# A change to a kernel

A Trainium2 kernel in raw Bass. Each change is traced through the code before it is run; then its result is given, and at the end why.

## The kernel

This version passes the check below. Parts that the changes do not touch are left out, as marked.

~~~python
from contextlib import ExitStack
import concourse.bass as bass
from concourse import mybir
ALU = mybir.AluOpType
ACT = mybir.ActivationFunctionType
AX_X = mybir.AxisListType.X
F32 = mybir.dt.float32
F32R = mybir.dt.float32r
BF16 = mybir.dt.bfloat16
I32 = mybir.dt.int32
P = 128
TPS = 4
ST = TPS * P
EPS = 1e-5
QB = 16
TWO22 = 4194304.0
TIE = 1.0 - 2.0 ** -24
HALF_STEP = 1.5 * TWO22
NO_SIGN = 0x7FFFFFFF
def at_least(eng, sem, value):
    if isinstance(value, int) and value <= 0:
        return
    eng.wait_ge(sem, value)
def capped(value, top):
    return min(value, top) if isinstance(value, int) else value
def block_kernel(nc, x, W_in, conv_w, conv_b, W_xproj, D_skip, W_out, w_gate, w_up, w_down, out):
    B, L, DM = x.shape
    DI = W_in.shape[1] // 2
    NS = (W_xproj.shape[1] - 1) // 2
    NX = W_xproj.shape[1]
    KC = conv_w.shape[2]
    FF = w_gate.shape[0]
    KM = DM // P
    NB = DI // P
    SPS = L // ST
    NSUP = B * SPS
    NT = NSUP * TPS
    FC = FF // P
    FR = FF - FC * P
    H3 = 3 * NS
    QX = DM // QB
    QH = FF // QB
# ... lines 43 to 46 left out
    with ExitStack() as ctx:
        def sb(name, shape, dt=F32):
            return ctx.enter_context(nc.sbuf_tensor(name, shape, dt))
        def sem(name):
            return ctx.enter_context(nc.semaphore(name))
# ... lines 52 to 55 left out
        wd_hi = sb("wd_hi", [P, FC + 1, DM], F32R)
        wd_lo = sb("wd_lo", [P, FC + 1, DM], F32R)
        wout = sb("wout", [P, NB, DM])
        wxp = sb("wxp", [P, NB, NX])
# ... lines 60 to 62 left out
        ident = sb("ident", [P, P])
# ... lines 64 to 72 left out
        xps = sb("xps", [P, KC - 1 + ST])
        hist = sb("hist", [P, NB, KC - 1])
        acc = sb("acc", [P, ST])
        xcs = sb("xcs", [P, 2, ST])
# ... lines 77 to 94 left out
        xqT = sb("xqT", [P, 2 * KM, P], F32R)
# ... lines 96 to 98 left out
        hqT = sb("hqT", [P, 2 * (FC + 1), P], F32R)
# ... lines 100 to 106 left out
        pgu = ctx.enter_context(nc.psum_tensor("pgu", [P, 3 * 512], F32))
        pa = ctx.enter_context(nc.psum_tensor("pa", [P, 512], F32))
        pb = ctx.enter_context(nc.psum_tensor("pb", [P, 512], F32))
        pc = ctx.enter_context(nc.psum_tensor("pc", [P, 512], F32))
        pd = ctx.enter_context(nc.psum_tensor("pd", [P, 512], F32))
        pe_ = ctx.enter_context(nc.psum_tensor("pe_", [P, 512], F32))
# ... lines 113 to 126 left out
        xt_l = sem("xt_l")
        xp_pe = sem("xp_pe")
        xp_copied = sem("xp_copied")
        hist_set = sem("hist_set")
        tap_done = sem("tap_done")
        conv = sem("conv")
        xc_ready = sem("xc_ready")
        xc_saved = [sem("xc_saved0"), sem("xc_saved1")]
        xct_pe = sem("xct_pe")
        xct_copied = sem("xct_copied")
        ssm_pe = sem("ssm_pe")
        ssm_added = sem("ssm_added")
# ... lines 139 to 146 left out
        h_added = sem("h_added")
        h_link = sem("h_link")
        h_ready = sem("h_ready")
        ct_pe = sem("ct_pe")
        ct_ready = sem("ct_ready")
        y_pe = sem("y_pe")
        yd_done = sem("yd_done")
# ... lines 154 to 156 left out
        r_done = sem("r_done")
# ... lines 158 to 166 left out
        xq_pe = sem("xq_pe")
        xqT_hi = sem("xqT_hi")
# ... lines 169 to 176 left out
        hqT_hi = sem("hqT_hi")
        hqT_lo = sem("hqT_lo")
        dn_pe = sem("dn_pe")
# ... lines 180 to 187 left out
        NWEIGHTS = 11
        flat_sz = szr[:, :, :, :].rearrange("p a b c -> p (a b c)")
        flat_xc = xcr[:, :, :, :].rearrange("p a b c -> p (a b c)")
        GW = (FC + 1) * DM
# ... lines 192 to 199 left out
        def blocks(ap):
            return ap.rearrange("p (n k) -> p n k", k=QB)
        def spread(ap):
            return ap.unsqueeze(2).broadcast_to([P, ap.shape[1], QB])
# ... lines 204 to 218 left out
        def wait_apart(eng, *waits):
            waits = [(sm, v if isinstance(v, int) else eng.to_reg(v)) for sm, v in waits
                     if not (isinstance(v, int) and v <= 0)]
            eng.wait_ge(id_ready, 2)
            for sm, v in waits:
                eng.wait_ge(sm, v)
        def exists(number, top=NT):
            return not isinstance(number, int) or 0 <= number < top
        def ring_place(s, j):
            if j > 0:
                return j - 1, s
            return NB - 1, ((s + SPS - 1) % SPS if isinstance(s, int) else s - 1)
        def late_y(j, s):
            return j == 0 and isinstance(s, int) and s == 0
        def tail_here(j, s, sg):
            return exists(sg - 1, NSUP) and j == (0 if late_y(0, s) else 1)
        block = ctx.enter_context(nc.Block())
        @block.sync
        def _(q):
            q.dma_start(raw_in.rearrange("p (k n) -> p k n", k=KM),
                        W_in.rearrange("(k p) n -> p k n", p=P)).then_inc(w_landed, 16)
            for raw, w in ((raw_g, w_gate), (raw_u, w_up)):
                v = raw.rearrange("p (c k) -> p c k", c=FC + 1)
                q.dma_start(v[:, 0:FC, :], w[0:FC * P, :].rearrange("(c p) k -> p c k", p=P))\
                    .then_inc(w_landed, 16)
                q.dma_start(v[0:FR, FC, :], w[FC * P:FF, :]).then_inc(w_landed, 16)
            q.dma_start(raw_d.rearrange("p (m k) -> p m k", m=KM),
                        w_down.rearrange("(m p) k -> p m k", p=P)).then_inc(w_landed, 16)
            q.dma_start(wout[:, :, :], W_out.rearrange("(c p) n -> p c n", p=P)).then_inc(w_landed, 16)
            q.dma_start(wxp[:, :, :], W_xproj.rearrange("(c p) n -> p c n", p=P)).then_inc(w_landed, 16)
            q.dma_start(cw[:, :, :], conv_w.rearrange("(c p) a k -> p c (a k)", p=P)).then_inc(w_landed, 16)
            with nc.allow_non_contiguous_dma(reason="512 values, once"):
# ... lines 251 to 253 left out
            def body(i, sg, b, s):
                for j in range(TPS):
                    u, w = 4 * sg + j, 4 * i + j
                    v, to, tz = u - 1, w - 4, w - 8
                    if exists(to + 1):
                        at_least(q, r_done, to)
                        q.dma_start(xres[:, (j + 1) % 2, :], xtile[to + 1])\
                            .then_inc(xres_landed[(j + 1) % 2], 16)
                    if j == 1 and exists(sg, NSUP) and not (isinstance(sg, int) and sg == NSUP - 1):
                        q.wait_ge(xt_pe, 2 * sg + 2)
                        q.dma_start(xin[:, :, :], xf[sg + 1]).then_inc(xin_landed, 16)
                    if exists(v):
                        jb, sb_ = ring_place(s, j)
                        wait_apart(q, (xc_ready, v + 1), (yd_done, w))
                        q.dma_start(xcr[:, jb, sb_, :], xcs[:, jb % 2, :]).then_inc(xc_saved[jb % 2], 16)
                    if exists(tz):
                        q.wait_ge(out_ready, tz + 1)
                        q.dma_start(of[tz], outb[:, j % 2, :]).then_inc(out_saved[j % 2], 16)
            walk(body, q.Fori, last=2)
            for k in range(2):
                q.wait_ge(out_saved[k], 16 * (NT // 2))
        @block.gpsimd
        def _(pool):
            pool.memset(ident[:, :], 0.0).then_inc(id_zero, 1)
            pool.wait_ge(id_zero, 1)
            pool.affine_select(out=ident[:, :], in_=ident[:, :], compare_op=ALU.not_equal, fill=1.0,
# ... lines 280 to 286 left out
            def gate(i, j, s, w):
                pool.wait_ge(yd_done, w + 1)
                pool.wait_ge(z_ready, w + 1)
                pool.tensor_tensor(g[:, s % 2, j, :], g[:, s % 2, j, :], szr[:, j, s, :], ALU.mult)\
                    .then_inc(g_ready, 1)
            def body(i, sg, b, s):
                for j in range(TPS):
                    u, w = 4 * sg + j, 4 * i + j
                    v, to, tx, tg, td, tz = u - 1, w - 4, w - 5, w - 6, w - 7, w - 8
                    p1, p2 = exists(sg, NSUP), exists(i, NSUP)
                    if p2 and not late_y(j, s):
                        gate(i, j, s, w)
                    if exists(tx):
                        pool.wait_ge(xq_link, 6 * tx + 6)
                        at_least(pool, xq_pe, tx)
                        pool.tensor_tensor(blocks(xqs[:, :]), blocks(xnq[:, :]), spread(qsx[:, 1, :]),
                                           ALU.mult).then_inc(xprod_done, 1)
                    if j == 0 and exists(v):
                        st = sg - 1
                        wait_apart(pool, (ssm_added, 4 * st + 4), (ct_pe, st))
                        c_in = ssm[:, :, 1 + NS:NX]
                        c2 = ccat[:, :, :].rearrange("p t (a n) -> p t a n", a=3)
                        pool.tensor_copy(c2[:, :, 0, :].bitcast(F32R), c_in)
                        pool.tensor_copy(c2[:, :, 2, :].bitcast(F32R), c_in).then_inc(cc_hi, 1)
                        pool.wait_ge(cc_hi, st + 1)
                        pool.tensor_tensor(c2[:, :, 1, :].bitcast(F32R), c_in, c2[:, :, 0, :], ALU.subtract)\
                            .then_inc(cc_ready, 1)
                    if exists(to):
                        wait_apart(pool, (mv1_done, to + 1), (r1_ready, to))
                        pool.tensor_scalar(rs1[:, :], mv1[:, 1:2], EPS, None, ALU.add).then_inc(rs1_eps, 1)
                        pool.wait_ge(rs1_eps, to + 1)
                        pool.tensor_tensor(rs1[:, :], rs1[:, :], nhalf[:, :], ALU.pow).then_inc(rs1_done, 1)
                        wait_apart(pool, (rs1_done, to + 1))
                        pool.tensor_scalar(nm1[:, :], mv1[:, 0:1], rs1[:, :], -1.0, ALU.mult, ALU.mult)\
                            .then_inc(nm1_done, 1)
                    if p1:
                        wait_apart(pool, (conv, 3 * u))
                        if isinstance(s, int) and s == 0:
                            pool.memset(xps[:, 0:KC - 1], 0.0).then_inc(hist_set, 1)
                        else:
                            pool.tensor_copy(xps[:, 0:KC - 1], hist[:, j, :]).then_inc(hist_set, 1)
                        wait_apart(pool, (hist_set, u + 1), (xp_copied, u + 1), (xc_ready, u))
                        pool.tensor_copy(hist[:, j, :], xps[:, ST:ST + KC - 1])
                        pool.tensor_scalar(acc[:, :], xps[:, KC - 1:KC - 1 + ST], cw[:, j, KC - 1:KC],
                                           cb[:, j:j + 1], ALU.mult, ALU.add).then_inc(tap_done, 1)
                    if exists(tg):
                        pool.wait_ge(hq_link, 6 * tg + 6)
                        pool.tensor_tensor(blocks(hbuf[:, FF:2 * FF]), blocks(hnq[:, :]),
                                           spread(qsh[:, 1, :]), ALU.mult).then_inc(hprod_done, 1)
                    if exists(td):
                        wait_apart(pool, (mv2_done, td + 1), (out_ready, td))
                        pool.tensor_scalar(rs2[:, :], mv2[:, 1:2], EPS, None, ALU.add).then_inc(rs2_eps, 1)
                        pool.wait_ge(rs2_eps, td + 1)
                        pool.tensor_tensor(rs2[:, :], rs2[:, :], nhalf[:, :], ALU.pow).then_inc(rs2_done, 1)
                        wait_apart(pool, (rs2_done, td + 1))
                        pool.tensor_scalar(nm2[:, :], mv2[:, 0:1], rs2[:, :], -1.0, ALU.mult, ALU.mult)\
                            .then_inc(nm2_done, 1)
                    if p2 and late_y(j, s):
                        gate(i, j, s, w)
            walk(body, pool.Fori)
        def weight_groups():
            groups = []
            for n, base in ((0, 0), (1, FF)):
                for k in range(KM):
                    rows = [(c, P if c < FC else FR) for c in range(FC + 1)]
                    for part in (rows[0:4], rows[4:]):
                        pieces = [(quant_w[n][0:m, c * DM + k * P:c * DM + (k + 1) * P], m)
                                  for c, m in part]
                        width = sum(m for _, m in part)
                        lo = base + part[0][0] * P
                        groups.append((P, pieces, wgu_hi[:, k, lo:lo + width], wgu_lo[:, k, lo:lo + width]))
            for c in range(FC + 1):
                m = P if c < FC else FR
                pieces = [(quant_w[2][:, h * FF + c * P:h * FF + c * P + m], P) for h in range(KM)]
                groups.append((m, pieces, wd_hi[0:m, c, :], wd_lo[0:m, c, :]))
            return groups
        W_GROUPS = weight_groups()
        W_NEEDS = [1] * 4 + [2] * 4 + [3] * (FC + 1)
        @block.tensor
        def _(pe):
            pe.wait_ge(id_ready, 2)
            for n, (rows, pieces, _, _) in enumerate(W_GROUPS):
                bank = (pa, pb)[n % 2]
                pe.wait_ge(wq_ready, W_NEEDS[n])
                at_least(pe, wt_lo, n - 1)
                at = 0
                for src, m in pieces:
                    mm = pe.transpose(bank[0:rows, at:at + m], src, ident[0:src.shape[0], 0:src.shape[0]])
                    at += m
                mm.then_inc(wt_pe, 1)
            pe.wait_ge(wt_lo, len(W_GROUPS))
            pe.wait_ge(win_l, 1)
            pe.wait_ge(w_landed, 16 * NWEIGHTS)
            def split_product(bank, n, pairs):
                for m, (lhsT, rhs) in enumerate(pairs):
                    mm = pe.matmul(bank, lhsT, rhs, start=(m == 0), stop=(m == len(pairs) - 1))
                return mm
            def y_product(j, s, b, i, w, ssm_before):
                wait_apart(pe, (h_ready, b + 1), (ct_ready, i + 1), (yd_done, w), (ssm_added, ssm_before))
                pe.matmul(pc[:, :], hcat[:, j * P:(j + 1) * P], ctr[:, s, :], start=True, stop=True)\
                    .then_inc(y_pe, 1)
            def projection(bank, cols):
                return split_product(bank, ST, [(win_hi[:, k, cols], xt_hi[:, k, :]) for k in range(KM)]
                                     + [(win_hi[:, k, cols], xt_lo[:, k, :]) for k in range(KM)]
                                     + [(win_lo[:, k, cols], xt_hi[:, k, :]) for k in range(KM)])
            def z_product(j, s, u, sg):
                at_least(pe, z_ready, u)
                if j == 0:
                    pe.wait_ge(xt_l, 2 * sg + 2)
                projection(pb[:, :], slice(DI + j * P, DI + (j + 1) * P)).then_inc(z_pe, 1)
            def partial_state(sg, y_before, xp_before, xct_before):
                pe.wait_ge(dB_ready, sg)
                pe.wait_ge(xct_copied, 4 * sg)
                pe.wait_ge(ssm_added, 4 * sg)
                at_least(pe, yd_done, y_before)
                for t in range(TPS):
                    mm = pe.matmul(pc[0:H3, :], dB[:, t, :], xct[:, t, :],
                                   start=(t == 0), stop=(t == TPS - 1))
                mm.then_inc(h_pe, 1)
                wait_apart(pe, (cc_ready, sg), (xp_copied, xp_before), (xct_copied, xct_before))
                for t in range(TPS):
                    mm = pe.transpose(pa[0:H3, t * P:(t + 1) * P], ccat[:, t, :], ident[:, :])
                mm.then_inc(ct_pe, 1)
            def output_projection(i, j, s, to, td):
                pe.wait_ge(g_ready, 4 * i)
                at_least(pe, hqT_hi, 2 * td + 2)
                at_least(pe, hqT_lo, 2 * td + 2)
                at_least(pe, r_done, to)
                for c in range(NB):
                    mm = pe.matmul(pd[:, 0:DM], g[:, (s + 1) % 2, c, j * P:(j + 1) * P],
                                   wout[:, c, :], start=(c == 0), stop=(c == NB - 1))
                mm.then_inc(o_pe, 1)
            def transposed_x(td, tx):
                pe.wait_ge(xprod_done, tx + 1)
                at_least(pe, hqT_hi, 2 * td + 1)
                at_least(pe, hqT_lo, 2 * td + 1)
                at_least(pe, xqT_lo, tx)
                for c in range(KM):
                    mm = pe.transpose(pe_[:, c * P:(c + 1) * P], xqs[:, c * P:(c + 1) * P], ident[:, :])
                mm.then_inc(xq_pe, 1)
            def body(i, sg, b, s):
                for j in range(TPS):
                    u, w = 4 * sg + j, 4 * i + j
                    v, to, tx, tg, td, tz = u - 1, w - 4, w - 5, w - 6, w - 7, w - 8
                    p1, p2 = exists(sg, NSUP), exists(i, NSUP)
                    jb = (j - 1) % NB
                    if j == 0 and p1:
                        pe.wait_ge(xin_landed, 16 * (sg + 1))
                        at_least(pe, xp_copied, u)
                        at_least(pe, z_ready, u)
                        for k in range(KM):
                            for t in range(TPS):
                                mm = pe.transpose((pa, pb)[k][:, t * P:(t + 1) * P],
                                                  xin[:, t, k * P:(k + 1) * P], ident[:, :])
                            mm.then_inc(xt_pe, 1)
                    if p2 and not late_y(j, s):
                        y_product(j, s, b, i, w, capped(v, NT))
                    if exists(tg):
                        pe.wait_ge(xqT_hi, tg + 1)
                        pe.wait_ge(xqT_lo, tg + 1)
                        at_least(pe, h_done, tg)
                        for lo in range(0, 2 * FF, 512):
                            hi_ = min(lo + 512, 2 * FF)
                            pairs = [(xqT[:, k, :], wgu_hi[:, k, lo:hi_]) for k in range(KM)] \
                                + [(xqT[:, k, :], wgu_lo[:, k, lo:hi_]) for k in range(KM)] \
                                + [(xqT[:, KM + k, :], wgu_hi[:, k, lo:hi_]) for k in range(KM)]
                            mm = split_product(pgu[:, lo:hi_], hi_ - lo, pairs)
                        mm.then_inc(gu_pe, 1)
                    if exists(td):
                        pe.wait_ge(hprod_done, td + 1)
                        at_least(pe, xqT_hi, capped(tx, NT))
                        at_least(pe, xqT_lo, capped(tx, NT))
                        for n in range(4):
                            mm = pe.transpose(pe_[:, n * P:(n + 1) * P],
                                              hbuf[:, FF + n * P:FF + (n + 1) * P], ident[:, :])
                        mm.then_inc(hq_pe, 1)
                        at_least(pe, r_done, capped(to, NT))
                        at_least(pe, r2_done, td)
                        for n in range(4, FC + 1):
                            mm = pe.transpose(pd[:, (n - 4) * P:(n - 3) * P],
                                              hbuf[:, FF + n * P:FF + (n + 1) * P], ident[:, :])
                        mm.then_inc(hq_pe, 1)
                    if not late_y(j, s) and p1:
                        z_product(j, s, u, sg)
                    if j == 1 and exists(to):
                        output_projection(i, j, s, to, td)
                    if j == 1 and exists(tx):
                        transposed_x(td, tx)
                    if j == 1 and tail_here(j, s, sg):
                        partial_state(sg, w + 1, u, v)
                    if exists(v):
                        pe.wait_ge(xc_ready, v + 1)
                        if j == 1:
                            at_least(pe, ct_ready, sg)
                        pe.wait_ge(xp_copied, v + 1)
                        if j == 0 and p1:
                            pe.wait_ge(xt_l, 2 * sg + 1)
                        for t in range(TPS):
                            mm = pe.transpose(pa[:, t * P:(t + 1) * P], xcs[:, jb % 2, t * P:(t + 1) * P],
                                              ident[:, :])
                        mm.then_inc(xct_pe, 1)
                        at_least(pe, yd_done, w if late_y(j, s) else w + 1)
                        at_least(pe, ssm_added, v)
                        if j == 1:
                            at_least(pe, h_added, sg)
                        for t in range(TPS):
                            mm = pe.matmul(pc[:, t * NX:(t + 1) * NX], xcs[:, jb % 2, t * P:(t + 1) * P],
                                           wxp[:, jb, :], start=True, stop=True)
                        mm.then_inc(ssm_pe, 1)
                    if j != 1 and exists(tx):
                        transposed_x(td, tx)
                    if j != 1 and exists(to):
                        output_projection(i, j, s, to, td)
                    if p1:
                        if j == 0:
                            pe.wait_ge(xt_l, 2 * sg + 2)
                        at_least(pe, xct_copied, u)
                        projection(pa[:, :], slice(j * P, (j + 1) * P)).then_inc(xp_pe, 1)
                    if exists(td):
                        pe.wait_ge(hqT_hi, 2 * td + 2)
                        pe.wait_ge(hqT_lo, 2 * td + 2)
                        pe.wait_ge(r_done, capped(to + 1, NT))
                        pairs = []
                        for c in range(FC + 1):
                            m_ = P if c < FC else FR
                            pairs += [(hqT[0:m_, c, :], wd_hi[0:m_, c, :]),
                                      (hqT[0:m_, c, :], wd_lo[0:m_, c, :]),
                                      (hqT[0:m_, FC + 1 + c, :], wd_hi[0:m_, c, :])]
                        split_product(pd[:, 0:DM], DM, pairs).then_inc(dn_pe, 1)
                    if j == 0 and tail_here(j, s, sg):
                        partial_state(sg, w, u + 1 if p1 else u, u)
                    if p2 and late_y(j, s):
                        y_product(j, s, b, i, w, u)
                    if late_y(j, s) and p1:
                        z_product(j, s, u, sg)
            walk(body, pe.Fori)
        @block.scalar
        def _(act):
            act.wait_ge(w_landed, 16 * NWEIGHTS)
            act.activation(win_hi[:, :, :].rearrange("p k n -> p (k n)"), raw_in, ACT.Copy).then_inc(win_h, 1)
            for n, (rows, pieces, hi, _) in enumerate(W_GROUPS):
                act.wait_ge(wt_pe, n + 1)
                act.activation(hi, (pa, pb)[n % 2][0:rows, 0:hi.shape[1]], ACT.Copy).then_inc(wt_hi, 1)
            def silu_table():
                act.activation(warm[:, :], ident[:, 0:1], ACT.Silu)
            def silu_z(i, j, s, u, w):
                act.wait_ge(z_pe, u + 1)
                if exists(i, NSUP):
                    act.wait_ge(g_ready, w + 1)
                act.activation(szr[:, j, s, :], pb[:, :], ACT.Silu).then_inc(z_ready, 1)
            def xc_copy(j, jb, v):
                act.wait_ge(xct_pe, v + 1)
                act.activation(xct[:, :, jb * P:(jb + 1) * P],
                               pa[:, :].rearrange("p (t n) -> p t n", t=TPS), ACT.Copy)\
                    .then_inc(xct_copied, 1)
            def c_copy(j, s, sg):
                act.wait_ge(ct_pe, sg)
                act.activation(ctr[:, ring_place(s, 0)[1], :], pa[0:H3, :], ACT.Copy).then_inc(ct_ready, 1)
            def softplus(sg):
                st = sg - 1
                act.wait_ge(ssm_added, 4 * st + 4)
                at_least(act, d_ready, st)
                act.activation(sp[:, 0, :], ssm[:, :, 0], ACT.Abs).then_inc(sp_link, 1)
                act.wait_ge(sp_link, 3 * st + 1)
                act.activation(sp[:, 1, :], sp[:, 0, :], ACT.Exp, scale=-1.0).then_inc(sp_link, 1)
                act.wait_ge(sp_link, 3 * st + 2)
                act.activation(sp[:, 2, :], sp[:, 1, :], ACT.Ln, bias=1.0).then_inc(sp_link, 1)
            def body(i, sg, b, s):
                for j in range(TPS):
                    u, w = 4 * sg + j, 4 * i + j
                    v, to, tx, tg, td, tz = u - 1, w - 4, w - 5, w - 6, w - 7, w - 8
                    p1 = exists(sg, NSUP)
                    jb = (j - 1) % NB
                    if j == 0 and p1:
                        for k in range(KM):
                            act.wait_ge(xt_pe, 2 * sg + k + 1)
                            act.activation(xt_hi[:, k, :], (pa, pb)[k][:, :], ACT.Copy).then_inc(xt_h, 1)
                    if exists(td):
                        act.wait_ge(hq_pe, 2 * td + 1)
                        act.activation(hqT[:, 0:4, :], pe_[:, :].rearrange("p (c n) -> p c n", c=4), ACT.Copy)\
                            .then_inc(hqT_hi, 1)
                        act.wait_ge(hq_pe, 2 * td + 2)
                        act.activation(hqT[:, 4:6, :], pd[:, 0:2 * P].rearrange("p (c n) -> p c n", c=2),
                                       ACT.Copy).then_inc(hqT_hi, 1)
                    if exists(tg):
                        act.wait_ge(gu_pe, tg + 1)
                        at_least(act, hq_link, 6 * tg)
                        act.activation(hbuf[:, 0:FF], pgu[:, 0:FF], ACT.Silu).then_inc(sg_ready, 1)
                    if exists(tx):
                        act.wait_ge(xq_link, 6 * tx + 4)
                        act.activation(xbig[:, :], xv[:, :], ACT.Abs, scale=TWO22).then_inc(xbig_ready, 1)
                    if exists(v):
                        act.wait_ge(conv, 3 * v + 3)
                        at_least(act, ssm_pe, v - 1)
                        at_least(act, xc_saved[jb % 2], 16 * (2 * (sg - (1 if j == 0 else 0)) + jb // 2))
                        act.activation(xcs[:, jb % 2, :], acc[:, :], ACT.Silu).then_inc(xc_ready, 1)
                    if exists(tz):
                        act.wait_ge(nm2_done, tz + 1)
                        at_least(act, out_saved[j % 2], 16 * (2 * i + j // 2 - 4))
                        act.activation(outb[:, j % 2, :], r2[:, :], ACT.Identity, bias=nm2[:, :],
                                       scale=rs2[:, :]).then_inc(out_ready, 1)
                    if j != 1 and exists(v):
                        xc_copy(j, jb, v)
                    if exists(tx):
                        act.wait_ge(xq_pe, tx + 1)
                        act.activation(xqT[:, 0:KM, :], pe_[:, 0:DM].rearrange("p (c n) -> p c n", c=KM), ACT.Copy)\
                            .then_inc(xqT_hi, 1)
                    if j == 0 and exists(v) and late_y(j, s):
                        softplus(sg)
                    if not late_y(j, s) and p1:
                        silu_z(i, j, s, u, w)
                    if exists(tg):
                        act.wait_ge(hq_link, 6 * tg + 4)
                        act.activation(hbuf[:, 0:FF], hbuf[:, FF:2 * FF], ACT.Abs, scale=TWO22)\
                            .then_inc(hbig_ready, 1)
                    if j == 1 and tail_here(j, s, sg):
                        c_copy(j, s, sg)
                    if j == 1 and exists(v):
                        xc_copy(j, jb, v)
                    if p1:
                        act.wait_ge(xp_pe, u + 1)
                        at_least(act, conv, 3 * u)
                        at_least(act, tap_done, u)
                        act.activation(xps[:, KC - 1:KC - 1 + ST], pa[:, :], ACT.Copy).then_inc(xp_copied, 1)
                    if j == 0 and tail_here(j, s, sg):
                        c_copy(j, s, sg)
                    if late_y(j, s) and p1:
                        silu_z(i, j, s, u, w)
                    if exists(to):
                        act.wait_ge(nm1_done, to + 1)
                        act.activation(r1[:, j, :], r1[:, j, :], ACT.Identity, bias=nm1[:, :], scale=rs1[:, :])\
                            .then_inc(r1_ready, 1)
                    if j == 0 and exists(v) and not late_y(j, s):
                        softplus(sg)
                        silu_table()
            walk(body, act.Fori)
        @block.vector
        def _(dve):
            def q_absmax(src, small):
                return dve.tensor_reduce(small[0], blocks(src), AX_X, ALU.max, apply_absolute_value=True)
            def q_scale(small):
                return dve.tensor_scalar(small[1], small[0], 1.0 / 6.0, 1e-12, ALU.mult, ALU.max)
            def q_inverse(small):
                return dve.reciprocal(small[2], small[1])
            def q_divide(src, small, v):
                return dve.scalar_tensor_tensor(blocks(v), blocks(src), -TIE, spread(small[2]),
                                                ALU.mult, ALU.mult)
            def q_add(v, big):
                return dve.scalar_tensor_tensor(v, big, HALF_STEP, v, ALU.max, ALU.add)
            def q_take(v, big, q):
                return dve.scalar_tensor_tensor(q, big, HALF_STEP, v, ALU.max, ALU.subtract)
            dve.memset(raw_g[FR:P, FC * DM:GW], 0.0)
            dve.memset(raw_u[FR:P, FC * DM:GW], 0.0).then_inc(w_zero, 1)
            dve.memset(hacc[:, :], 0.0).then_inc(w_zero, 1)
            dve.memset(hbuf[:, 2 * FF:FF + (FC + 1) * P], 0.0).then_inc(w_zero, 1)
            dve.wait_ge(w_landed, 16 * NWEIGHTS)
            dve.wait_ge(w_zero, 3)
            count = [0]
            def wlink(ins):
                count[0] += 1
                ins.then_inc(wq_link, 1)
                dve.wait_ge(wq_link, count[0])
# ... lines 649 to 668 left out
            def y_skip(i, j, s, w):
                dve.wait_ge(y_pe, w + 1)
                dve.wait_ge(xc_saved[j % 2], 16 * (2 * i + j // 2 + 1))
                at_least(dve, o_pe, 4 * i - 4)
                dve.scalar_tensor_tensor(g[:, s % 2, j, :], xcr[:, j, s, :], dsk[:, j:j + 1], pc[:, :],
                                         ALU.mult, ALU.add).then_inc(yd_done, 1)
            def delta_b(sg):
                st = sg - 1
                dve.wait_ge(sp_link, 3 * st + 3)
                dve.scalar_tensor_tensor(delta[:, :], ssm[:, :, 0], 0.0, sp[:, 2, :],
                                         ALU.max, ALU.add).then_inc(d_ready, 1)
                dve.wait_ge(d_ready, st + 1)
                at_least(dve, h_pe, st)
                dve.tensor_tensor(
                    dB[:, :, :].rearrange("p t (a n) -> p t a n", a=3),
                    ssm[:, :, 1:1 + NS].unsqueeze(2).broadcast_to([P, TPS, 3, NS]),
                    delta[:, :].unsqueeze(2).unsqueeze(3).broadcast_to([P, TPS, 3, NS]),
                    ALU.mult).then_inc(dB_ready, 1)
            def add_state(sg, s, b):
                st = sg - 1
                dve.wait_ge(h_pe, st + 1)
                at_least(dve, h_added, st)
                dve.tensor_tensor(hacc[:, :], hacc[:, :], pc[0:H3, :], ALU.add).then_inc(h_added, 1)
                if isinstance(s, int) and s == 0:
                    dve.wait_ge(h_added, st + 1)
                    dve.tensor_scalar(hcat[:, :], hacc[:, :], 1.0 / L, None, ALU.mult)\
                        .then_inc(h_link, 1)
                    dve.wait_ge(h_link, 2 * b + 1)
                    dve.scalar_tensor_tensor(hcat[2 * NS:H3, :], hacc[2 * NS:H3, :], 1.0 / L,
                                             hcat[2 * NS:H3, :], ALU.mult, ALU.subtract)\
                        .then_inc(h_link, 1)
                    dve.wait_ge(h_link, 2 * b + 2)
                    dve.memset(hacc[:, :], 0.0).then_inc(h_ready, 1)
                    dve.wait_ge(h_ready, b + 1)
            def add_projection(j, v, sg):
                dve.wait_ge(ssm_pe, v + 1)
                view = pc[:, 0:TPS * NX].rearrange("p (t n) -> p t n", t=TPS)
                if j == 1:
                    at_least(dve, dB_ready, sg)
                    at_least(dve, cc_ready, sg)
                    dve.tensor_copy(ssm[:, :, :], view).then_inc(ssm_added, 1)
                else:
                    dve.wait_ge(ssm_added, v)
                    dve.tensor_tensor(ssm[:, :, :], ssm[:, :, :], view, ALU.add).then_inc(ssm_added, 1)
            def body(i, sg, b, s):
                for j in range(TPS):
# ... lines 715 to 719 left out
                    def tap(k):
                        if not exists(v):
                            return
                        if k == 0:
                            dve.wait_ge(tap_done, v + 1)
                        else:
                            dve.wait_ge(conv, 3 * v + k)
                        dve.scalar_tensor_tensor(acc[:, :], xps[:, k:k + ST], cw[:, jb, k:k + 1], acc[:, :],
                                                 ALU.mult, ALU.add).then_inc(conv, 1)
                    if j == 0 and p1:
                        for k in range(KM):
                            dve.wait_ge(xt_h, 2 * sg + k + 1)
                            dve.tensor_tensor(xt_lo[:, k, :], (pa, pb)[k][:, :], xt_hi[:, k, :],
                                              ALU.subtract).then_inc(xt_l, 1)
                    if p2 and not late_y(j, s):
                        y_skip(i, j, s, w)
# ... lines 736 to 750 left out
                    if exists(td):
                        dve.wait_ge(hqT_hi, 2 * td + 1)
                        dve.tensor_tensor(hqT[:, FC + 1:FC + 5, :], pe_[:, :].rearrange("p (c n) -> p c n", c=4),
                                          hqT[:, 0:4, :], ALU.subtract).then_inc(hqT_lo, 1)
                        dve.wait_ge(hqT_hi, 2 * td + 2)
                        dve.tensor_tensor(hqT[:, FC + 5:FC + 7, :],
                                          pd[:, 0:2 * P].rearrange("p (c n) -> p c n", c=2),
                                          hqT[:, 4:6, :], ALU.subtract).then_inc(hqT_lo, 1)
                    if exists(tx):
                        dve.wait_ge(xbig_ready, tx + 1)
                        q_add(xv[:, :], xbig[:, :]).then_inc(xq_link, 1)
                        dve.wait_ge(xq_link, 6 * tx + 5)
                        q_take(xv[:, :], xbig[:, :], xnq[:, :]).then_inc(xq_link, 1)
                    if j == 1 and tail_here(j, s, sg):
                        delta_b(sg)
                    if exists(tg):
# ... lines 767 to 769 left out
                    if j != 1 and exists(v):
                        add_projection(j, v, sg)
                    if exists(tg):
                        dve.wait_ge(h_done, tg + 1)
                        q_absmax(h, small_h).then_inc(hq_link, 1)
                    if exists(to):
                        dve.wait_ge(o_pe, to + 1)
                        dve.wait_ge(xres_landed[j % 2], 16 * (2 * i + j // 2 - 1))
                        dve.tensor_tensor(r1[:, j, :], pd[:, 0:DM], xres[:, j % 2, :], ALU.add)\
                            .then_inc(r_done, 1)
                    if exists(tg):
                        at_least(dve, hprod_done, tg)
                        dve.wait_ge(hq_link, 6 * tg + 1)
                        q_scale(small_h).then_inc(hq_link, 1)
                    if exists(to):
                        wait_apart(dve, (r_done, to + 1))
                        dve.bn_stats(st1[:, :], r1[:, j, :]).then_inc(st1_done, 1)
                    if exists(tg):
                        dve.wait_ge(hq_link, 6 * tg + 2)
                        q_inverse(small_h).then_inc(hq_link, 1)
                    if exists(to):
                        wait_apart(dve, (st1_done, to + 1), (r1_ready, to))
                        dve.bn_aggr(mv1[:, :], st1[:, :]).then_inc(mv1_done, 1)
                    if exists(tg):
                        dve.wait_ge(hq_link, 6 * tg + 3)
                        q_divide(h, small_h, h).then_inc(hq_link, 1)
                    if exists(tx):
                        dve.wait_ge(xqT_hi, tx + 1)
                        dve.tensor_tensor(xqT[:, KM:2 * KM, :], pe_[:, 0:DM].rearrange("p (c n) -> p c n", c=KM),
                                          xqT[:, 0:KM, :], ALU.subtract).then_inc(xqT_lo, 1)
                    if exists(tg):
                        dve.wait_ge(hbig_ready, tg + 1)
                        q_add(h, hbuf[:, 0:FF]).then_inc(hq_link, 1)
                        dve.wait_ge(hq_link, 6 * tg + 5)
                        q_take(h, hbuf[:, 0:FF], hnq[:, :]).then_inc(hq_link, 1)
                    if j == 1 and tail_here(j, s, sg):
                        add_state(sg, s, b)
                    if j == 1 and exists(v):
                        add_projection(j, v, sg)
                    if j == 0 and tail_here(j, s, sg):
                        delta_b(sg)
                    if exists(td):
                        dve.wait_ge(dn_pe, td + 1)
                        at_least(dve, out_ready, td)
                        dve.tensor_tensor(r2[:, :], pd[:, 0:DM], r1[:, (j - 3) % TPS, :], ALU.add)\
                            .then_inc(r2_done, 1)
                        dve.wait_ge(r2_done, td + 1)
                        dve.bn_stats(st2[:, :], r2[:, :]).then_inc(st2_done, 1)
                        wait_apart(dve, (st2_done, td + 1))
                        dve.bn_aggr(mv2[:, :], st2[:, :]).then_inc(mv2_done, 1)
                    if j == 0 and tail_here(j, s, sg):
                        add_state(sg, s, b)
                    if p2 and late_y(j, s):
                        y_skip(i, j, s, w)
            walk(body, dve.Fori)
_INS = ['L0_attn_x', 'L0_attn_W_in', 'L0_attn_conv_w', 'L0_attn_conv_b', 'L0_attn_W_xproj', 'L0_attn_D',
        'L0_attn_W_out', 'L0_ffn_w_gate', 'L0_ffn_w_up', 'L0_ffn_w_down']
def kernel(**inputs):
    import numpy as _np
    import concourse.bacc as _bacc
    from concourse import mybir as _mybir
    from concourse.bass_utils import run_bass_kernel_spmd as _run
    nc = _bacc.Bacc("TRN2", target_bir_lowering=False, num_devices=1)
    arrays, args = {}, []
    for name in _INS:
        a = _np.ascontiguousarray(inputs[name])
        arrays[f"in_{name}_dram"] = a
        args.append(nc.dram_tensor(f"in_{name}_dram", a.shape, _mybir.dt.from_np(a.dtype), kind="ExternalInput").ap())
    shape = inputs['L0_attn_x'].shape
    args.append(nc.dram_tensor("out_0_dram", shape, _mybir.dt.float32, kind="ExternalOutput").ap())
# ... lines 840 to 843 left out
~~~

## The check

Each version is built for the chip and then run in the instruction-level simulator with its race detector on. The run must end, and the outputs must be finite and agree with the reference within bounds. A version can fail by a data race, a semaphore race, a deadlock, NaN or inf, wrong values, a read of memory that it has not written, or a refusal by the build. The simulator fills memory that was never written with NaN and refuses most reads of bytes that still belong to an earlier tile.

## Change 1, to the kernel above

~~~diff
--- before.py
+++ after.py
@@ -394,7 +394,7 @@
                 if j == 0:
                     pe.wait_ge(xt_l, 2 * sg + 2)
                 projection(pb[:, :], slice(DI + j * P, DI + (j + 1) * P)).then_inc(z_pe, 1)
-            def partial_state(sg, y_before, xp_before, xct_before):
+            def partial_state(sg, y_before):
                 pe.wait_ge(dB_ready, sg)
                 pe.wait_ge(xct_copied, 4 * sg)
                 pe.wait_ge(ssm_added, 4 * sg)
@@ -403,6 +403,7 @@
                     mm = pe.matmul(pc[0:H3, :], dB[:, t, :], xct[:, t, :],
                                    start=(t == 0), stop=(t == TPS - 1))
                 mm.then_inc(h_pe, 1)
+            def transposed_c(sg, xp_before, xct_before):
                 wait_apart(pe, (cc_ready, sg), (xp_copied, xp_before), (xct_copied, xct_before))
                 for t in range(TPS):
                     mm = pe.transpose(pa[0:H3, t * P:(t + 1) * P], ccat[:, t, :], ident[:, :])
@@ -424,6 +425,37 @@
                 for c in range(KM):
                     mm = pe.transpose(pe_[:, c * P:(c + 1) * P], xqs[:, c * P:(c + 1) * P], ident[:, :])
                 mm.then_inc(xq_pe, 1)
+            def transposed_conv(j, jb, sg, u, v, p1):
+                pe.wait_ge(xc_ready, v + 1)
+                if p1:
+                    pe.wait_ge(xp_copied, u + 1)
+                if j == 1:
+                    at_least(pe, ct_ready, sg)
+                for t in range(TPS):
+                    mm = pe.transpose(pa[:, t * P:(t + 1) * P], xcs[:, jb % 2, t * P:(t + 1) * P],
+                                      ident[:, :])
+                mm.then_inc(xct_pe, 1)
+            def state_projection(j, jb, s, sg, v, w):
+                pe.wait_ge(xc_ready, v + 1)
+                at_least(pe, yd_done, w if late_y(j, s) else w + 1)
+                at_least(pe, ssm_added, v)
+                if j == 1:
+                    at_least(pe, h_added, sg)
+                for t in range(TPS):
+                    mm = pe.matmul(pc[:, t * NX:(t + 1) * NX], xcs[:, jb % 2, t * P:(t + 1) * P],
+                                   wxp[:, jb, :], start=True, stop=True)
+                mm.then_inc(ssm_pe, 1)
+            def down_projection(to, td):
+                pe.wait_ge(hqT_hi, 2 * td + 2)
+                pe.wait_ge(hqT_lo, 2 * td + 2)
+                pe.wait_ge(r_done, capped(to + 1, NT))
+                pairs = []
+                for c in range(FC + 1):
+                    m_ = P if c < FC else FR
+                    pairs += [(hqT[0:m_, c, :], wd_hi[0:m_, c, :]),
+                              (hqT[0:m_, c, :], wd_lo[0:m_, c, :]),
+                              (hqT[0:m_, FC + 1 + c, :], wd_hi[0:m_, c, :])]
+                split_product(pd[:, 0:DM], DM, pairs).then_inc(dn_pe, 1)
             def body(i, sg, b, s):
                 for j in range(TPS):
                     u, w = 4 * sg + j, 4 * i + j
@@ -432,7 +464,7 @@
                     jb = (j - 1) % NB
                     if j == 0 and p1:
                         pe.wait_ge(xin_landed, 16 * (sg + 1))
-                        at_least(pe, xp_copied, u)
+                        at_least(pe, xct_copied, v)
                         at_least(pe, z_ready, u)
                         for k in range(KM):
                             for t in range(TPS):
@@ -466,55 +498,34 @@
                             mm = pe.transpose(pd[:, (n - 4) * P:(n - 3) * P],
                                               hbuf[:, FF + n * P:FF + (n + 1) * P], ident[:, :])
                         mm.then_inc(hq_pe, 1)
-                    if not late_y(j, s) and p1:
-                        z_product(j, s, u, sg)
-                    if j == 1 and exists(to):
-                        output_projection(i, j, s, to, td)
-                    if j == 1 and exists(tx):
-                        transposed_x(td, tx)
-                    if j == 1 and tail_here(j, s, sg):
-                        partial_state(sg, w + 1, u, v)
-                    if exists(v):
-                        pe.wait_ge(xc_ready, v + 1)
-                        if j == 1:
-                            at_least(pe, ct_ready, sg)
-                        pe.wait_ge(xp_copied, v + 1)
-                        if j == 0 and p1:
-                            pe.wait_ge(xt_l, 2 * sg + 1)
-                        for t in range(TPS):
-                            mm = pe.transpose(pa[:, t * P:(t + 1) * P], xcs[:, jb % 2, t * P:(t + 1) * P],
-                                              ident[:, :])
-                        mm.then_inc(xct_pe, 1)
-                        at_least(pe, yd_done, w if late_y(j, s) else w + 1)
-                        at_least(pe, ssm_added, v)
-                        if j == 1:
-                            at_least(pe, h_added, sg)
-                        for t in range(TPS):
-                            mm = pe.matmul(pc[:, t * NX:(t + 1) * NX], xcs[:, jb % 2, t * P:(t + 1) * P],
-                                           wxp[:, jb, :], start=True, stop=True)
-                        mm.then_inc(ssm_pe, 1)
-                    if j != 1 and exists(tx):
-                        transposed_x(td, tx)
-                    if j != 1 and exists(to):
-                        output_projection(i, j, s, to, td)
                     if p1:
                         if j == 0:
                             pe.wait_ge(xt_l, 2 * sg + 2)
-                        at_least(pe, xct_copied, u)
+                        at_least(pe, xct_copied, v)
+                        at_least(pe, xp_copied, u)
                         projection(pa[:, :], slice(j * P, (j + 1) * P)).then_inc(xp_pe, 1)
+                    if not late_y(j, s) and p1:
+                        z_product(j, s, u, sg)
+                    if j != 1 and exists(v):
+                        state_projection(j, jb, s, sg, v, w)
+                    if exists(tx):
+                        transposed_x(td, tx)
+                    if exists(to):
+                        output_projection(i, j, s, to, td)
+                    if j == 1 and tail_here(j, s, sg):
+                        partial_state(sg, w + 1)
+                    if j != 1 and exists(v):
+                        transposed_conv(j, jb, sg, u, v, p1)
                     if exists(td):
-                        pe.wait_ge(hqT_hi, 2 * td + 2)
-                        pe.wait_ge(hqT_lo, 2 * td + 2)
-                        pe.wait_ge(r_done, capped(to + 1, NT))
-                        pairs = []
-                        for c in range(FC + 1):
-                            m_ = P if c < FC else FR
-                            pairs += [(hqT[0:m_, c, :], wd_hi[0:m_, c, :]),
-                                      (hqT[0:m_, c, :], wd_lo[0:m_, c, :]),
-                                      (hqT[0:m_, FC + 1 + c, :], wd_hi[0:m_, c, :])]
-                        split_product(pd[:, 0:DM], DM, pairs).then_inc(dn_pe, 1)
+                        down_projection(to, td)
+                    if j == 1 and tail_here(j, s, sg):
+                        transposed_c(sg, u + 1, v)
+                    if j == 1 and exists(v):
+                        transposed_conv(j, jb, sg, u, v, p1)
+                        state_projection(j, jb, s, sg, v, w)
                     if j == 0 and tail_here(j, s, sg):
-                        partial_state(sg, w, u + 1 if p1 else u, u)
+                        partial_state(sg, w)
+                        transposed_c(sg, u + 1 if p1 else u, u)
                     if p2 and late_y(j, s):
                         y_product(j, s, b, i, w, u)
                     if late_y(j, s) and p1:
@@ -580,6 +591,17 @@
                         at_least(act, ssm_pe, v - 1)
                         at_least(act, xc_saved[jb % 2], 16 * (2 * (sg - (1 if j == 0 else 0)) + jb // 2))
                         act.activation(xcs[:, jb % 2, :], acc[:, :], ACT.Silu).then_inc(xc_ready, 1)
+                    if p1:
+                        act.wait_ge(xp_pe, u + 1)
+                        at_least(act, conv, 3 * u)
+                        at_least(act, tap_done, u)
+                        act.activation(xps[:, KC - 1:KC - 1 + ST], pa[:, :], ACT.Copy).then_inc(xp_copied, 1)
+                    if not late_y(j, s) and p1:
+                        silu_z(i, j, s, u, w)
+                    if exists(tx):
+                        act.wait_ge(xq_pe, tx + 1)
+                        act.activation(xqT[:, 0:KM, :], pe_[:, 0:DM].rearrange("p (c n) -> p c n", c=KM), ACT.Copy)\
+                            .then_inc(xqT_hi, 1)
                     if exists(tz):
                         act.wait_ge(nm2_done, tz + 1)
                         at_least(act, out_saved[j % 2], 16 * (2 * i + j // 2 - 4))
@@ -587,14 +609,8 @@
                                        scale=rs2[:, :]).then_inc(out_ready, 1)
                     if j != 1 and exists(v):
                         xc_copy(j, jb, v)
-                    if exists(tx):
-                        act.wait_ge(xq_pe, tx + 1)
-                        act.activation(xqT[:, 0:KM, :], pe_[:, 0:DM].rearrange("p (c n) -> p c n", c=KM), ACT.Copy)\
-                            .then_inc(xqT_hi, 1)
                     if j == 0 and exists(v) and late_y(j, s):
                         softplus(sg)
-                    if not late_y(j, s) and p1:
-                        silu_z(i, j, s, u, w)
                     if exists(tg):
                         act.wait_ge(hq_link, 6 * tg + 4)
                         act.activation(hbuf[:, 0:FF], hbuf[:, FF:2 * FF], ACT.Abs, scale=TWO22)\
@@ -603,11 +619,6 @@
                         c_copy(j, s, sg)
                     if j == 1 and exists(v):
                         xc_copy(j, jb, v)
-                    if p1:
-                        act.wait_ge(xp_pe, u + 1)
-                        at_least(act, conv, 3 * u)
-                        at_least(act, tap_done, u)
-                        act.activation(xps[:, KC - 1:KC - 1 + ST], pa[:, :], ACT.Copy).then_inc(xp_copied, 1)
                     if j == 0 and tail_here(j, s, sg):
                         c_copy(j, s, sg)
                     if late_y(j, s) and p1:
@@ -804,8 +815,6 @@
                         q_take(h, hbuf[:, 0:FF], hnq[:, :]).then_inc(hq_link, 1)
                     if j == 1 and tail_here(j, s, sg):
                         add_state(sg, s, b)
-                    if j == 1 and exists(v):
-                        add_projection(j, v, sg)
                     if j == 0 and tail_here(j, s, sg):
                         delta_b(sg)
                     if exists(td):
@@ -817,6 +826,8 @@
                         dve.bn_stats(st2[:, :], r2[:, :]).then_inc(st2_done, 1)
                         wait_apart(dve, (st2_done, td + 1))
                         dve.bn_aggr(mv2[:, :], st2[:, :]).then_inc(mv2_done, 1)
+                    if j == 1 and exists(v):
+                        add_projection(j, v, sg)
                     if j == 0 and tail_here(j, s, sg):
                         add_state(sg, s, b)
                     if p2 and late_y(j, s):
~~~

### Trace

1. Hunks in order.
   - PE helpers: `partial_state` loses its ccat transposes to the new `transposed_c` (bank pa, ct_pe). New helpers are `transposed_conv` (pa, xct_pe), `state_projection` (pc, ssm_pe) and `down_projection` (pd, dn_pe).
   - PE x transposes (pa, pb): the wait changes from xp_copied u to xct_copied v.
   - PE body: `projection(pa)` now comes first, then z, state_projection (j != 1), transposed_x, output_projection, partial_state (j 1), transposed_conv (j != 1), down, then for j 1 transposed_c, transposed_conv and state_projection. At j 0, partial_state and transposed_c close the tail.
   - ACT: the xps copy, silu_z and the xqT copy move ahead of outb and xc_copy.
   - DVE: add_projection at j 1 moves behind the r2 chain.

2. x transposes, j 0. Take u=4, v=3. In slot 3, the last PE user of pa is transposed_conv for v=2, which raises xct_pe to 3. `at_least(pe, xct_copied, v)` asks for 3, so its reader has finished. transposed_conv in slot 3 itself waited for xp_copied 4, which covers the older projection. pb waits for z_ready 4. At u=0 both waits are dropped by `at_least`, and the weight phase ended with wt_lo. These uses are ordered.

3. The rest of the pa cycle in an ordinary slot, u=6 (j 2). projection waits for xct_copied 5, which is slot 5's conv transposes, and for xp_copied 6. transposed_conv then waits for xp_copied 7, and ACT's xc_copy follows. If sg = NSUP and j = 0, p1 is false and transposed_conv has only `xc_ready, v + 1`. Is xc_copy for v-1 still reading pa? ACT issued that copy one slot before the Silu that raises xc_ready to v+1. The Trainium skill calls the ScalarE queue strict FIFO. The kernel already leans on a later increment covering an earlier unsignalled instruction on the same engine (Pool's hist copy before tap_done), so this is weak but likely accepted.

4. xcs reuse. For j != 1, ssm_pe now rises before the conv transposes read xcs. ACT's Silu for v waits for ssm_pe v-1 and overwrites the slot of v-2. Does conv of v-2 still read? ACT has already passed `act.wait_ge(xct_pe, v)` in xc_copy of v-1, whose PE transposes come after those of v-2. This is closed by that wait.

5. Deadlock, ordinary slot. The ACT xps copy needs xp_pe u+1, and PE's projection needs only the previous slot's xct_copied and xp_copied plus, at j 0, xt_l. silu_z needs z_pe, issued right after. The xqT copy needs xq_pe; transposed_x needs xprod_done, which comes from Pool after xq_link 6tx+6, from DVE after xbig_ready, and that ACT instruction is earlier in the slot. At j != 1, state_projection ahead of it needs xc_ready (earlier on ACT) and ssm_added v from the previous slot. No cycle appears.

6. Deadlock at j 1. PE partial_state needs dB_ready sg, and delta_b on DVE precedes the o_pe wait. DVE then meets h_pe, dn_pe and ssm_pe in that order, and PE gives h_pe, dn_pe and ssm_pe in that order. ACT c_copy then xc_copy match transposed_c then transposed_conv. pc: partial_state waits for yd_done w+1 and ssm_added 4sg, and state_projection waits for h_added sg. All match.

7. transposed_c in bank pa, s != 0 (j 1). It waits for cc_ready, xp_copied u+1 and xct_copied v. The next pa writer is transposed_conv with `at_least(pe, ct_ready, sg)`. The projection at j 2 waits for slot 1's xct_copied, later on ACT than c_copy. This path is ordered.

8. transposed_c at a batch boundary, s == 0 (j 0). With sg = SPS and p1 true, slot u=4sg ends with transposed_c(sg, u+1, u) into pa[0:H3], ct_pe = sg. ACT's `c_copy` then reads pa and raises ct_ready to sg. In slot j 1 the next pa writer is now `projection(pa[:, :], ...)`, guarded by `xct_copied, v` and `xp_copied, u`. Before the change, transposed_conv with its ct_ready sg wait stood in front of that projection. Now that wait comes only afterwards. Does either remaining count imply c_copy? With u1 = 4sg+1, xct_copied 4sg is slot 0's xc_copy and xp_copied 4sg+1 is slot 0's xps copy. Both stand before `if j == 0 and tail_here(j, s, sg): c_copy(...)` in ACT's program. Neither implies it.

9. Other PE waits between the two writers.
   - Late y_product: h_ready b+1 rests on h_pe through DVE, with no c_copy in it. ct_ready i+1 has i = sg-SPS, which is an old count when SPS > 1.
   - Late z_product: z_ready u0, from an earlier slot.
   - Slot 1 y_product: yd_done w from slot 0's y_skip, which needs y_pe, xc_saved and o_pe. ssm_added is slot 0's.
   - Gate/up: xqT_hi, xqT_lo and h_done of slot 0, all produced from ACT work before c_copy.
   - hq transposes: hprod_done, r_done and r2_done of slot 0. r2 waits for out_ready td, raised before c_copy.
   The first signals ACT raises after c_copy are z_ready u0+1 and r1_ready. z_ready is waited for by z_product, now behind the projection, and r1_ready feeds slot 1's xprod_done, also waited for later. So nothing orders c_copy's read of pa against the projection's write to the same bank and partitions.

10. Reach of that place. It needs p1 with s == 0 and sg > 0, so more than one batch, and SPS > 1. The shapes and walk are not printed. The b argument, h_link 2*b, the hacc clear at a boundary and the j 1 tail branch all point to both. The Trainium skill's PSUM page says a TensorE write and a ScalarE read on one bank and quadrant at once collide, and colliding reads return wrong data.

11. Weighing. Operands are legal and unchanged, and no buffer grows. Steps 2 to 7 close, step 3 with slight doubt. The fault of steps 8 and 9 is a missing order on pa between ACT's `c_copy` and PE's j 1 projection after a batch boundary. The forecast is a data race report; wrong C values could follow but would come second.

Verdict before the run: it fails with a data race (chance of passing: 8 in 100).

### Result

The version failed with a data race.

~~~text
PsumBankConflict: PSUM bank conflict (core 0): PE WRITE(pa) and the earlier Activation READ(pa) both use PSUM bank 3, partitions 0-31, and nothing orders them: the earlier instruction is Activation instruction #109 and engine PE is only synchronized with Activation instructions through #108.
Prior Instruction I-8707 : ACT Activation wait:S[ct_pe]>=4 out=[dt.float32r@ctr_set+1536:[[2048, 48], [1, 512]]] in=[dt.float32@pa_set:[[512, 48], [1, 512]], 0, 1, 0] func=ActivationFunctionType.Copy  update:S[ct_ready]++1
Current Instruction I-3511 :  PE Matmult wait:S[xp_copied]>=17 out=[dt.float32@pa_set:[[512, 128], [1, 512]]] in=[dt.float32r@xt_hi_set:[[1024, 128], [1, 512]], dt.float32r@win_hi_set+128:[[2048, 128], [1, 128]]] start_tensor_calc=True stop_tensor_calc=False tile_size=(128, 128) tile_position=(0, 0) 
~~~

## Trying a fix

Step 8 names it: Activation instruction #109 is `c_copy` after `ct_pe` 4, and the PE write waiting for `xp_copied` 17 is the j 1 `projection` at sg 4. It needs `ct_ready` sg there, only where the tail stood at j 0.

~~~diff
--- before.py
+++ after.py
@@ -504,4 +504,6 @@
                         at_least(pe, xct_copied, v)
                         at_least(pe, xp_copied, u)
+                        if j == 1 and late_y(0, s):
+                            at_least(pe, ct_ready, sg)
                         projection(pa[:, :], slice(j * P, (j + 1) * P)).then_inc(xp_pe, 1)
                     if not late_y(j, s) and p1:
~~~

The wait puts `c_copy` of slot 0 before the first pa write of slot 1. Its `transposed_c` precedes the wait in PE order, and ACT reaches `c_copy` on slot 0 signals alone, so no cycle forms. Where the tail is at j 1, the condition is false; an unconditional wait would deadlock. At sg 0 `at_least` drops it. The remaining risk is a second fault elsewhere in the reordering, or something in the left-out `walk`. Chance of passing: 86 in 100.

The patched version passed the check.

The run confirms that the added wait closes the reported race and that no deadlock or second fault shows under the check; the patched version was not run on a chip. The patch cures the fault. At the j 1 projection after a batch boundary it holds PE until `c_copy` is done, and the new order of the change stays.

## Why change 1 failed

The deciding rule is the message's: two engines on the same bank and partitions with nothing ordering them.

The passing kernel protected the read. The conv transposes, with `at_least(pe, ct_ready, sg)`, preceded the projection, which also waited for `xct_copied` u, a copy behind `c_copy` on ACT.

The Trainium skill's PSUM page says a simultaneous TensorE write and ScalarE read on one bank and quadrant raises `PSUM_COLLISION`, with mostly wrong read data. On a chip the results can come out wrong when the two accesses overlap in time (not run).

The trace in hindsight. The forecast was right. Step 8 decided it: neither `xct_copied, v` nor `xp_copied, u` implies `c_copy`. Step 9 rightly tested PE's other waits, `z_ready` u0+1 coming only after the projection. Steps 9 and 10 rested partly on the left-out walk and shapes ("i = sg-SPS", more than one batch). The message settles that the boundary is reached at sg = 4. The doubt in step 3, on a last slot without the `xp_copied` wait, named no race, and the patched version passed with that code unchanged.

To carry over. When a write to a shared PSUM bank is moved ahead of a block that held a wait, check every earlier reader of the bank, including those on boundary iterations. Confirm that at least one remaining wait is ordered after that read: its count is raised at or after the read on the reader's engine by a compute instruction or a drain, or by an instruction elsewhere that is itself ordered after the read.
